# A change to a kernel

A Trainium2 kernel in raw Bass. Each change is traced through the code before it is run; then its result is given, and at the end why.

## The inputs

From the reference program:

~~~python
kernel_name = 'mk_conv_attn_hybrid_d2_conv_nchw384_r4_ec6125'
~~~

The reference program's inputs, by name, type and shape:

~~~text
x: float32 [16, 96, 16, 16]
L0_conv_weight_coord: float32 [1, 4, 2]
L0_conv_radius: float32 [1, 4, 1, 1]
L0_conv_weights: float32 [1, 96, 4]
L1_attn_w_attn: float32 [96, 288]
L1_attn_w_proj: float32 [96, 96]
L1_ffn_W1: float32 [384, 96]
L1_ffn_b1: float32 [384]
L1_ffn_W2: float32 [96, 384]
L1_ffn_b2: float32 [96]
~~~

## The kernel

This version passes the check below. Parts that the changes do not touch are left out, as marked.

~~~python
from contextlib import ExitStack
import numpy as np
import concourse.bass as bass
from concourse import mybir
F32 = mybir.dt.float32
BF16 = mybir.dt.bfloat16
ALU = mybir.AluOpType
ACT = mybir.ActivationFunctionType
AX = mybir.AxisListType
ds = bass.ds
P = 128
B, C, SIDE = 16, 96, 16
T = SIDE * SIDE
NT = T // P
HEADS = 6
HD = C // HEADS
KSIZE = 11
POINTS = 4
PAIRS = B // 2
HID = 4 * C
HC = HID // P
QGROUPS = 5
GB = B // QGROUPS
GT = GB * T
FIRST = 2 * T
SPANS = [slice(0, FIRST), slice(FIRST, GT)]
TILES = [range(0, FIRST // P), range(FIRST // P, GT // P)]
GN_GROUP = 3
W1_ROWS = HID // QGROUPS
W2_ROWS = C // QGROUPS
GN_EPS, LN_EPS, Q_EPS, QB = 1e-5, 1e-5, 1e-5, 128.0
NEG = -1e30
SLOTS = [(0, 0), (0, 1), (0, 2), (1, 0), (1, 1), (2, 0)]
KROWS = len(SLOTS) * HD
GN_COLS = [slice(0, 2), slice(2, 4), slice(4, 8), slice(8, B)]
X_LOADS = [slice(0, 2), slice(2, 4), slice(4, 8), slice(8, 12), slice(12, B)]
LN2_COLS = [slice(g * GB * NT, (g + 1) * GB * NT) for g in range(QGROUPS)]
RING = 6
FIRST_ORDER = [(5, 4, 6), (4, 5, 6, 2, 3), (1, 2, 3, 5, 6)]
def shape_constants():
    lin = np.linspace(-1.0, 1.0, KSIZE).astype(np.float32)
    pad = KSIZE // 2
    row = np.arange(P)
    ix, o = row % SIDE, np.arange(SIDE)
    dx = ix[:, None] - o[None] + pad
    gx = np.where((dx >= 0) & (dx < KSIZE), lin[np.clip(dx, 0, KSIZE - 1)], np.float32(1e30))
    gy = []
    for half in range(NT):
        iy = half * (P // SIDE) + row // SIDE
        dy = iy[:, None] - o[None] + pad
        gy.append(np.where((dy >= 0) & (dy < KSIZE), lin[np.clip(KSIZE - 1 - dy, 0, KSIZE - 1)], np.float32(1e30)))
    inv = (1.0 / np.float32(10000.0) ** (np.arange(0, HD, 2, dtype=np.float32) / np.float32(HD))).astype(np.float32)
    ang = np.repeat(np.arange(T, dtype=np.float32)[:, None] * inv[None], 2, axis=1)
    sign = np.where(np.arange(HD) % 2 == 0, -1.0, 1.0).astype(np.float32)
    lay = lambda t: np.tile(t.reshape(NT, P, 1, HD), (1, 1, 2 * HEADS, 1)).transpose(1, 0, 2, 3).reshape(P, -1)
    parts = [gx, gy[0], gy[1], lay(np.cos(ang)), lay(np.sin(ang) * sign)]
    return np.ascontiguousarray(np.concatenate([a.astype(np.float32) for a in parts], axis=1))
N_GRID = SIDE + NT * SIDE
N_ROPE = NT * 2 * C
O_COS, O_SIN = N_GRID, N_GRID + N_ROPE
N_CONST = N_GRID + 2 * N_ROPE
def build(nc, x, x_tok, cone_row, conv_w, w_attn, w_proj, w1, b1, w2, b2, const, out):
    x_v = x.rearrange("b c h w -> c b (h w)")
    out_v = out.rearrange("b c h w -> c b (h w)")
    with ExitStack() as ctx:
        def sb(name, shape, dt=F32):
            return ctx.enter_context(nc.sbuf_tensor(name, shape, dt))
        def sem(name):
            return ctx.enter_context(nc.semaphore(name))
        xn_ring = sb("xn_ring", [C, 2, 2, T])
        tok = sb("tok", [P, B, NT, C])
        xs_ring = sb("xs_ring", [P, 2, POINTS, NT, 2, C])
        toep = sb("toep", [P, POINTS, NT, SIDE, SIDE])
        cst = sb("cst", [P, N_CONST])
        cone_bc = sb("cone_bc", [P, POINTS * 3])
        same = sb("same", [C, C])
        cw_bc = sb("cw_bc", [P, POINTS, C])
        grid_t = sb("grid_t", [P, POINTS, N_GRID])
# ... lines 79 to 88 left out
        gn_mv = sb("gn_mv", [C, B, 2])
        gn_tmp = sb("gn_tmp", [C, 3, B])
        gn_mean = sb("gn_mean", [C, B])
# ... lines 92 to 125 left out
        w1_b = sb("w1_b", [C + 1, HID])
        w2_b = sb("w2_b", [P, HC, C])
        w_sum = sb("w_sum", [P, 2, QGROUPS])
        w_mean = sb("w_mean", [P, 2, QGROUPS])
        b2_s = sb("b2_s", [C, 1])
# ... lines 131 to 150 left out
        bank = ctx.enter_context(nc.psum_tensor("bank", [P, 8, 512], F32))
        s_xall = [sem(f"s_xall{i}") for i in range(len(X_LOADS))]
        s_cone_row = sem("s_cone_row")
        s_offsets = sem("s_offsets")
        s_xs0 = sem("s_xs0")
        s_weights = sem("s_weights")
        s_xtok = [sem(f"s_xtok{i}") for i in range(4)]
# ... lines 158 to 165 left out
        s_cw = sem("s_cw")
# ... lines 167 to 172 left out
        s_gsq = sem("s_gsq")
# ... lines 174 to 178 left out
        s_toep = sem("s_toep")
# ... lines 180 to 182 left out
        s_gnsteps = sem("s_gnsteps")
# ... lines 184 to 191 left out
        s_xnt = sem("s_xnt")
        s_xs = sem("s_xs")
        s_cv = sem("s_cv")
# ... lines 195 to 269 left out
        def gn_sums(k, moment):
            first = GN_COLS[k].start + B * moment
            n = GN_COLS[k].stop - GN_COLS[k].start
            return bank[0:C, 4, first:first + n]
        def load_x_all(eng, k):
            eng.dma_start(x_all[:, X_LOADS[k], :], x_v[:, X_LOADS[k], :]).then_inc(s_xall[k], 16)
        def x2_bank(g, part):
            return {(0, 0): 0, (0, 1): 1, (1, 0): 2, (1, 1): 1}.get((g, part), 7)
        def wait(eng, semaphore, count):
            if isinstance(count, int) and count <= 0:
                return
            eng.wait_ge(semaphore, count)
        def run(step, start, last):
            for n in range(start, last):
                step(0, n)
        @block.sync
        def _(sp):
            load_x_all(sp, 0)
            sp.dma_start(cw_bc[:].rearrange("p k c -> p (k c)"), conv_w.broadcast_to([P, POINTS * C])).then_inc(s_cw, 16)
            sp.dma_start(wa[:], w_attn).then_inc(s_wa, 16)
            def load_tokens(k):
                sp.dma_start(tok[:, 4 * k:4 * k + 4, :, :], x_tok[:, 4 * k:4 * k + 4, :, :]).then_inc(s_xtok[k], 16)
            load_x_all(sp, 3)
            load_tokens(0)
            sp.wait_ge(s_ones16, 1)
            sp.dma_start(stack[KROWS:KROWS + 1, :, :, 1, :].rearrange("o r h n -> o (r h) n"), ones16[:]
                         ).then_inc(s_kones, 16)
            sp.dma_start(cst[:, O_COS:N_CONST], const[:, O_COS:N_CONST]).then_inc(s_ropet, 16)
            for k in range(1, 4):
                load_tokens(k)
            sp.dma_start(wp[:], w_proj).then_inc(s_weights, 16)
            sp.wait_ge(s_xn, PAIRS)
            def stack_image(b):
                slot = b % RING
                sp.wait_ge(s_p0, b + 1)
                sp.wait_ge(s_p1, b + 1)
                sp.wait_ge(s_p2, b + 1)
                wait(sp, s_sk, HEADS * (b - RING + 1))
                for r, (kp, qp) in enumerate(SLOTS):
                    q_part = parts[0:C, ds((b * 6 + qp) * T, T)]
                    src = bass.AP(q_part.tensor, q_part.offset, [q_part.ap[0], [(3 + kp - qp) * T, 2], [1, T]])
                    dst = stack[r * HD:(r + 1) * HD, slot, :, :, :].rearrange("d h s n -> d (h s n)")
                    sp.dma_start(dst, src).then_inc(s_stack[slot], 16)
            def max_row(b):
                slot = b % RING
                sp.wait_ge(s_mtc, b + 1)
                for t in range(NT):
                    sp.dma_start(stack[KROWS:KROWS + 1, slot, :, 0, t * P:(t + 1) * P],
                                 nmax_t[t * HEADS:(t + 1) * HEADS, b % 2, :]).then_inc(s_mrow[slot], 16)
            for b in range(RING):
                stack_image(b)
            max_row(0)
            max_row(1)
            for b in range(2, B):
                max_row(b)
                if b + RING - 2 < B:
                    stack_image(b + RING - 2)
            def store(g, batches, cols):
                n = batches.stop - batches.start
                sp.dma_start(out_v[:, batches, :], out_ring[:, g % 2, cols].rearrange("c (b n) -> c b n", b=n)
                             ).then_inc(s_store[g % 2], 16)
            for g in range(QGROUPS - 1):
                if g == QGROUPS - 2:
                    sp.wait_ge(s_last, 1)
                    sp.dma_start(out_v[:, B - 1, :], last_out).then_inc(s_last_store, 16)
                sp.wait_ge(s_out, 2 * (g + 1))
                store(g, slice(g * GB, (g + 1) * GB), slice(0, GT))
            g = QGROUPS - 1
            sp.wait_ge(s_out, 2 * g + 1)
            store(g, slice(g * GB, g * GB + FIRST // T), SPANS[0])
            sp.wait_ge(s_out, 2 * g + 2)
            store(g, slice(g * GB + FIRST // T, (g + 1) * GB), SPANS[1])
            sp.wait_ge(s_store[0], 16 * 4)
            sp.wait_ge(s_store[1], 16 * 2)
            sp.wait_ge(s_last_store, 16)
        @block.gpsimd
        def _(pool):
# ... lines 347 to 361 left out
            nc.gpsimd.affine_select(out=mask[:], in_=mask[:], compare_op=ALU.is_ge, fill=NEG, base=0,
                                    pattern=[[-1, P]], channel_multiplier=1)
            nc.gpsimd.memset(ones16[:], 1.0).then_inc(s_ones16, 1)
            nc.gpsimd.memset(clip_at[:, 0:1], QB - Q_EPS)
            nc.gpsimd.memset(clip_at[:, 1:2], -(QB - Q_EPS))
            nc.gpsimd.memset(ones[:], 1.0).then_inc(s_setup, 1)
            def gn_rstds(k):
                cols = GN_COLS[k]
                pool.wait_ge(s_gvar, k + 1)
                nc.gpsimd.tensor_tensor(gn_rstd[:, cols], gn_tmp[:, 2, cols], mhalf[0:C, cols],
                                        ALU.pow).then_inc(s_grstd, 1)
            pool.wait_ge(s_cone_row, 16)
            pool.wait_ge(s_offsets, 16)
            at = cone_bc[:, 0:2 * POINTS].rearrange("p (q k) -> p q k", k=2)
            for k, cols in enumerate((slice(0, SIDE), slice(SIDE, N_GRID))):
                n = cols.stop - cols.start
                last = nc.gpsimd.tensor_tensor(
                    grid_t[:, :, cols], cst[:, cols].unsqueeze(1).broadcast_to([P, POINTS, n]),
                    at[:, :, k].unsqueeze(2).broadcast_to([P, POINTS, n]), ALU.subtract)
            last.then_inc(s_grid, 1)
            pool.wait_ge(s_grid, 1)
            nc.gpsimd.tensor_scalar(grid_n[:], grid_t[:], -1.0, None, ALU.mult).then_inc(s_grid, 1)
            gn_rstds(0)
            nc.gpsimd.memset(v_ring[:], 1.0).then_inc(s_vones, 1)
            gn_rstds(1)
            gn_rstds(2)
            def sines(i, n0, u):
                b = 2 * (n0 + 2 * i) + u
                wait(pool, s_qk, b + 1)
                wait(pool, s_rope, b - 1)
                swapped = qk_ring[:, u, :].rearrange("p (n t) -> p n t", t=2)[:, :, ::-1]
                nc.gpsimd.tensor_tensor(rs_ring[:, u, :].rearrange("p (n t) -> p n t", t=2), swapped,
                                        cst[:, O_SIN:O_SIN + N_ROPE].rearrange("p (n t) -> p n t", t=2),
                                        ALU.mult).then_inc(s_rsin, 1)
            def third(i, n0, u):
                b = 2 * (n0 + 2 * i) + u
                wait(pool, s_p1, b + 1)
                nc.gpsimd.tensor_tensor(parts_v[:, ds(2 * b, 2), 2, :], rest_ring[:, u], parts_v[:, ds(2 * b, 2), 1, :],
                                        ALU.subtract).then_inc(s_p2, 1)
            def ln_rstds(i, n0):
                wait(pool, s_lnvar, n0 + 2 * i + 1)
                nc.gpsimd.tensor_tensor(ln_rstd[:, n0 % 2, :], ln_var[:, n0 % 2, :], mhalf[:, 0:4],
                                        ALU.pow).then_inc(s_lnrstd, 1)
# ... lines 405 to 470 left out
            def limit_part(g):
                pool.wait_ge(s_sc2, g + 1)
                y = y2_ring[:, g % 2, SPANS[1]]
                lo, hi = lim2[0:C, g % 2, 2:3], lim2[0:C, g % 2, 1:2]
                nc.gpsimd.tensor_scalar(y, y, hi, lo, ALU.min, ALU.max).then_inc(s_clip2b, 1)
            second_rstd(3)
            second_norm(3)
# ... lines 478 to 482 left out
                limit_part(g)
        @block.scalar
        def _(act):
            act.dma_start(cone_bc[:], cone_row.broadcast_to([P, POINTS * 3])).then_inc(s_cone_row, 16)
            act.dma_start(cst[:, 0:N_GRID], const[:, 0:N_GRID]).then_inc(s_offsets, 16)
            load_x_all(act, 1)
            load_x_all(act, 2)
            load_x_all(act, 4)
            act.dma_start(w1_b[0:C, :], w1).then_inc(s_weights, 16)
            act.dma_start(w2_b[:], w2).then_inc(s_weights, 16)
            act.dma_start(w1_b[C:C + 1, :], b1.rearrange("(o c) -> o c", o=1)).then_inc(s_weights, 16)
            act.dma_start(b2_s[:], b2.rearrange("(c o) -> c o", o=1), allow_slow_non_contiguous=True).then_inc(s_weights, 16)
            def normalise(i, n0):
                j, s = n0 + 2 * i, n0 % 2
                wait(act, s_xnt, j - 1)
                for u in range(2):
                    b = 2 * j + u
                    last = nc.scalar.activation(xn_ring[:, s, u, :],
                                                x_all[:, ds(b, 1), :].rearrange("c o n -> c (o n)"), ACT.Identity,
                                                bias=gn_shift[:, ds(b, 1)], scale=gn_rstd[:, ds(b, 1)])
                last.then_inc(s_xn, 1)
            def cone_relu(p):
                act.wait_ge(s_cone, p + 1)
                m = toep[:, p].rearrange("p t y x -> p (t y x)")
                nc.scalar.activation(m, m, ACT.Relu).then_inc(s_toep, 1)
            def qkv_out(i, n0, u):
                b = 2 * (n0 + 2 * i) + u
# ... lines 510 to 520 left out
            def second_cast(i, n0, u):
                b = 2 * (n0 + 2 * i) + u
                wait(act, s_rest, b + 1)
                nc.scalar.copy(parts_v[:, ds(2 * b, 2), 1, :], rest_ring[:, u]).then_inc(s_p1, 1)
# ... lines 525 to 561 left out
            normalise(0, 0)
            cone_relu(0)
            cone_relu(1)
            act.wait_ge(s_gshift, 2)
            normalise(0, 1)
            cone_relu(2)
            cone_relu(3)
            act.wait_ge(s_wac, 1)
            nc.scalar.copy(wa[:], bank[0:C, 6, 0:3 * C]).then_inc(s_wacopy, 1)
            act.wait_ge(s_gshift, 3)
# ... lines 572 to 589 left out
            def values(b):
                nc.scalar.copy(v_ring[:, b % 2, :, :, 0:HD].rearrange("p t h d -> p (t h) d"),
                               v_all[:, b, :, :].rearrange("p t (h d) -> p (t h) d", d=HD)).then_inc(s_v, 1)
            def sums_out(b):
                act.wait_ge(s_pv, b + 1)
                wait(act, s_otr, b - 1)
                nc.scalar.copy(o_ring[:, b % 2, :], bank[0:C, 7, :]).then_inc(s_o, 1)
# ... lines 597 to 688 left out
        def _(dve):
# ... lines 690 to 695 left out
            def gn_stats(batches):
                for b in batches:
                    for k in range(len(X_LOADS)):
                        if b == X_LOADS[k].start:
                            dve.wait_ge(s_xall[k], 16)
                    nc.vector.bn_stats(gn_st[:, b, :], x_all[:, b, :]).then_inc(s_gst, 1)
            def gn_channels(k):
                cols = GN_COLS[k]
                for b in range(cols.start, cols.stop):
                    dve.wait_ge(s_gst, b + 1)
                    last = nc.vector.bn_aggr(gn_mv[:, b, :], gn_st[:, b, :])
                last.then_inc(s_gmv, 1)
            def gn_means(k):
                cols = GN_COLS[k]
                dve.wait_ge(s_gps, 2 * k + 1)
                nc.vector.tensor_scalar(gn_mean[:, cols], gn_sums(k, 0), 1.0 / GN_GROUP, None,
                                        ALU.mult).then_inc(s_gnsteps, 1)
                dve.wait_ge(s_gnsteps, 3 * k + 1)
                nc.vector.tensor_tensor(gn_tmp[:, 0, cols], gn_mv[:, cols, 0], gn_mean[:, cols],
                                        ALU.subtract).then_inc(s_gnsteps, 1)
                dve.wait_ge(s_gnsteps, 3 * k + 2)
                nc.vector.tensor_tensor(gn_tmp[:, 1, cols], gn_tmp[:, 0, cols], gn_tmp[:, 0, cols],
                                        ALU.mult).then_inc(s_gnsteps, 1)
                dve.wait_ge(s_gnsteps, 3 * k + 3)
                nc.vector.tensor_tensor(gn_tmp[:, 0, cols], gn_tmp[:, 1, cols], gn_mv[:, cols, 1],
                                        ALU.add).then_inc(s_gsq, 1)
            def gn_vars(k):
                cols = GN_COLS[k]
                dve.wait_ge(s_gps, 2 * k + 2)
                nc.vector.tensor_scalar(gn_tmp[:, 2, cols], gn_sums(k, 1), 1.0 / GN_GROUP,
                                        GN_EPS, ALU.mult, ALU.add).then_inc(s_gvar, 1)
            def cone(p):
                gx = grid_t[:, p, 0:SIDE].unsqueeze(1).broadcast_to([P, NT * SIDE, SIDE])
                gy = grid_t[:, p, SIDE:N_GRID].unsqueeze(2).broadcast_to([P, NT * SIDE, SIDE])
                nc.vector.tensor_tensor(toep[:, p].rearrange("p t y x -> p (t y) x"), gx, gy,
                                        ALU.add).then_inc(s_cone, 1)
            def gn_shifts(k):
                cols = GN_COLS[k]
                dve.wait_ge(s_grstd, k + 1)
                nc.vector.scalar_tensor_tensor(gn_shift[:, cols], gn_mean[:, cols], -1.0, gn_rstd[:, cols],
                                               ALU.mult, ALU.mult).then_inc(s_gshift, 1)
            def weigh(i, n0):
                j, s = n0 + 2 * i, n0 % 2
                dve.wait_ge(s_xnt, j + 1)
                wait(dve, s_cv, j - 1)
                src = bank[:, s, 0:NT * 2 * C].rearrange("p (k c) -> p k c", c=C)
                for p in range(POINTS):
                    w = cw_bc[:, p, :].unsqueeze(1).broadcast_to([P, NT * 2, C])
                    last = nc.vector.tensor_tensor(xs_ring[:, s, p].rearrange("p t b c -> p (t b) c"), src, w, ALU.mult)
                last.then_inc(s_xs, 1)
            def weigh_first(p):
                src = bank[:, 0, 0:NT * 2 * C].rearrange("p (k c) -> p k c", c=C)
                w = cw_bc[:, p, :].unsqueeze(1).broadcast_to([P, NT * 2, C])
                nc.vector.tensor_tensor(xs_ring[:, 0, p].rearrange("p t b c -> p (t b) c"), src, w,
                                        ALU.mult).then_inc(s_xs0 if p < POINTS - 1 else s_xs, 1)
            dve.wait_ge(s_cone_row, 16)
            nc.vector.reciprocal(nrinv[:, 0, :], cone_bc[:, 2 * POINTS:3 * POINTS]).then_inc(s_rinv, 1)
            dve.wait_ge(s_rinv, 1)
            nc.vector.tensor_scalar(nrinv[:, 1, :], nrinv[:, 0, :], -1.0, None, ALU.mult).then_inc(s_rinv, 1)
            gn_stats(range(0, 2))
            gn_channels(0)
            gn_means(0)
            dve.wait_ge(s_grid, 2)
            nc.vector.tensor_tensor(grid_t[:], grid_t[:], grid_n[:], ALU.max).then_inc(s_grid, 1)
            dve.wait_ge(s_rinv, 2)
            dve.wait_ge(s_grid, 3)
            nc.vector.tensor_tensor(grid_t[:], grid_t[:], nrinv[:, 1, :].unsqueeze(2).broadcast_to(
                [P, POINTS, N_GRID]), ALU.mult).then_inc(s_grid, 1)
            gn_vars(0)
            gn_stats(range(2, 4))
            gn_channels(1)
            dve.wait_ge(s_grid, 4)
            nc.vector.tensor_scalar(grid_t[:, :, SIDE:N_GRID], grid_t[:, :, SIDE:N_GRID], 1.0, None,
                                    ALU.add).then_inc(s_grid, 1)
            gn_means(1)
            gn_shifts(0)
            dve.wait_ge(s_grid, 5)
            cone(0)
            gn_vars(1)
            cone(1)
            dve.wait_ge(s_cw, 16)
            dve.wait_ge(s_xnt, 1)
            weigh_first(0)
            gn_shifts(1)
            weigh_first(1)
            cone(2)
            weigh_first(2)
            cone(3)
            weigh_first(3)
            gn_stats(range(4, 8))
            gn_channels(2)
            weigh(0, 1)
            gn_means(2)
            gn_stats(range(8, 10))
            gn_vars(2)
            gn_stats(range(10, 12))
            gn_shifts(2)
            def cosines(i, n0, u):
                b = 2 * (n0 + 2 * i) + u
                dve.wait_ge(s_qk, b + 1)
                wait(dve, s_rope, b - 1)
                nc.vector.tensor_tensor(rc_ring[:, u, :], qk_ring[:, u, :], cst[:, O_COS:O_COS + N_ROPE],
                                        ALU.mult).then_inc(s_rcos, 1)
            def second_parts(i, n0, u):
                b = 2 * (n0 + 2 * i) + u
                dve.wait_ge(s_p0, b + 1)
                wait(dve, s_p2, b - 1)
                nc.vector.tensor_tensor(rest_ring[:, u], bank[0:C, 7, :].rearrange("c (s n) -> c s n", s=2),
                                        parts_v[:, ds(2 * b, 2), 0, :], ALU.subtract).then_inc(s_rest, 1)
            def add_conv(i, n0):
                q = n0 + 2 * i
                if q % 2 == 0:
                    dve.wait_ge(s_xtok[q // 2], 16)
                dve.wait_ge(s_cv, q + 1)
                t_q = tok[:, ds(2 * q, 2), :, :]
                src = bank[:, 2 + n0 % 2, 0:NT * 2 * C].rearrange("p (t b c) -> p b t c", t=NT, b=2)
                if q == 0:
                    nc.vector.tensor_tensor(tok[:, 0:2, 0, :], bank[:, 2, 0:2 * C].rearrange("p (b c) -> p b c", b=2),
                                            tok[:, 0:2, 0, :], ALU.add)
                    t_q = tok[:, 0:2, 1, :]
                    src = bank[:, 5, 0:2 * C].rearrange("p (b c) -> p b c", b=2)
                nc.vector.tensor_tensor(t_q, src, t_q, ALU.add).then_inc(s_tok, 1)
            def ln_stats(i, n0):
                q, s = n0 + 2 * i, n0 % 2
                wait(dve, s_tok, q + 1)
                for t in range(4):
                    last = nc.vector.bn_stats(ln_st[:, s, t, :], tok[:, ds(2 * q + t // 2, 1), t % 2, :]
                                              .rearrange("p o c -> p (o c)"))
                last.then_inc(s_lnst, 1)
                wait(dve, s_lnst, q + 1)
                for t in range(4):
                    last = nc.vector.bn_aggr(ln_mv[:, s, t, :], ln_st[:, s, t, :])
                last.then_inc(s_lnmv, 1)
                dve.wait_ge(s_lnmv, q + 1)
                nc.vector.tensor_scalar(ln_var[:, s, :], ln_mv[:, s, :, 1], LN_EPS, None, ALU.add).then_inc(s_lnvar, 1)
# ... lines 831 to 999 left out
            def hidden_partial(g):
                dve.wait_ge(s_am1, g + 1)
                nc.vector.tensor_reduce(gmax1[:, 0:1], amax1[:, 0:6 if g == 0 else 5], op=ALU.max, axis=AX.X).then_inc(s_gm1, 1)
# ... lines 1003 to 1037 left out
            def output_max(g, part):
                dve.wait_ge(s_y2, 2 * g + part + 1)
                return nc.vector.tensor_reduce(amax2[0:C, part:part + 1], y2_ring[:, g % 2, SPANS[part]],
                                               op=ALU.max, axis=AX.X, apply_absolute_value=True)
            def output_partial(g):
                dve.wait_ge(s_am2, g + 1)
                nc.vector.tensor_reduce(gmax2[0:C, 0:1], amax2[0:C, :], op=ALU.max, axis=AX.X).then_inc(s_gm2, 1)
            def output_top(g):
                dve.wait_ge(s_row2, g + 1)
                nc.vector.tensor_reduce(top2[:], bank[0:1, 6 if g < QGROUPS - 2 else 7, 0:C], op=ALU.max, axis=AX.X).then_inc(s_top2, 1)
            def output_bounds(g):
                dve.wait_ge(s_all2, g + 1)
                bounds(C, bank[0:C, 6 if g < QGROUPS - 2 else 7, 0:1], gmax2[0:C, :], lim2[0:C, g % 2, :],
                       (s_bd2, s_sc2), g + 1)
            def limit_last(g):
                y = y2_ring[:, g % 2, SPANS[0]]
                dve.wait_ge(s_sc2, g + 1)
                lo, hi = lim2[0:C, g % 2, 2:3], lim2[0:C, g % 2, 1:2]
                nc.vector.tensor_scalar(y, y, hi, lo, ALU.min, ALU.max).then_inc(s_clip2, 1)
            def scaled_output(g, part):
                if g >= QGROUPS - 2 and part == 1:
                    dve.wait_ge(s_clip2b, g - QGROUPS + 3)
                else:
                    dve.wait_ge(s_clip2, g + 1)
                dve.wait_ge(s_t2t, g + 1)
                wait(dve, s_store[g % 2], 16 * (g // 2))
                cols = SPANS[part]
                n = cols.stop - cols.start
                if g == QGROUPS - 1:
                    t = bank[0:C, 2 + part, 0:n]
                elif g == QGROUPS - 2:
                    t = bank[0:C, part, 0:n]
                else:
                    t = bank[0:C, 7, :] if part == 0 else bank[0:C, 6, T:2 * T]
                nc.vector.scalar_tensor_tensor(out_ring[:, g % 2, cols], y2_ring[:, g % 2, cols], lim2[0:C, g % 2, 0:1], t,
                                               ALU.mult, ALU.add).then_inc(s_out, 1)
# ... lines 1074 to 1123 left out
            output_top(f)
            output_max(g, 0)
            output_bounds(f)
            limit_last(f)
            output_max(g, 1).then_inc(s_am2, 1)
            output_partial(g)
            scaled_output(f, 0)
            output_top(g)
            scaled_output(f, 1)
            output_bounds(g)
            limit_last(g)
            scaled_output(g, 0)
            scaled_output(g, 1)
        @block.tensor
        def _(pe):
            def gn_mean_sums(k):
                cols = GN_COLS[k]
                pe.wait_ge(s_gmv, k + 1)
                nc.tensor.matmul(gn_sums(k, 0), same[:], gn_mv[:, cols, 0], start=True, stop=True).then_inc(s_gps, 1)
            def gn_var_sums(k):
                cols = GN_COLS[k]
                pe.wait_ge(s_gsq, k + 1)
                nc.tensor.matmul(gn_sums(k, 1), same[:], gn_tmp[:, 0, cols],
                                 start=True, stop=True).then_inc(s_gps, 1)
            def warm_up(count):
                for k in range(count):
                    nc.tensor.matmul(bank[:, 7, 0:P], ident[:], ident[:], start=True, stop=True)
            pe.wait_ge(s_ident, 1)
            warm_up(8)
            pe.wait_ge(s_same, 2)
            gn_mean_sums(0)
            warm_up(1)
            gn_var_sums(0)
            warm_up(2)
            gn_mean_sums(1)
            warm_up(1)
            gn_var_sums(1)
            warm_up(1)
            def transpose_pair(i, n0):
                j, s = n0 + 2 * i, n0 % 2
                pe.wait_ge(s_xn, j + 1)
                wait(pe, s_xs, j - 1)
                for t in range(NT):
                    for u in range(2):
                        k = 2 * t + u
                        last = nc.tensor.transpose(bank[:, s, k * C:(k + 1) * C], xn_ring[:, s, u, t * P:(t + 1) * P],
                                                   ident[0:C, 0:C])
                last.then_inc(s_xnt, 1)
            def convolve(i, n0, t, k):
                s = n0 % 2
                dst = bank[:, 2 + s, t * 2 * C:(t + 1) * 2 * C]
                for p in range(POINTS):
                    w = toep[:, p, k].rearrange("p y x -> p (y x)")[:, t * P:(t + 1) * P]
                    last = nc.tensor.matmul(dst, w, xs_ring[:, s, p, k].rearrange("p b c -> p (b c)"),
                                            start=(k == 0 and p == 0), stop=(k == NT - 1 and p == POINTS - 1))
                return last
            def transpose_qk(i, n0, u):
                b = 2 * (n0 + 2 * i) + u
                pe.wait_ge(s_rope, b + 1)
                wait(pe, s_rest, b)
                for side in range(2):
                    for t in range(NT):
                        last = nc.tensor.transpose(bank[0:C, 7, side * T + t * P:side * T + (t + 1) * P],
                                                   qr_ring[:, u, (2 * t + side) * C:(2 * t + side + 1) * C], ident[:])
                last.then_inc(s_qkt, 1)
            def project_qkv(i, n0, u):
                b = 2 * (n0 + 2 * i) + u
                if u == 0:
                    pe.wait_ge(s_lt, n0 + 2 * i + 1)
                wait(pe, s_qk, b)
                wait(pe, s_vc, b)
                for t in range(NT):
                    last = nc.tensor.matmul(bank[:, 5 + t, 0:3 * C],
                                            lt_ring[:, n0 % 2, (2 * u + t) * P:(2 * u + t + 1) * P], wa[:],
                                            start=True, stop=True)
                last.then_inc(s_qkv, 1)
            def transpose_ln(i, n0):
                pe.wait_ge(s_xl, n0 + 2 * i + 1)
                wait(pe, s_lt, n0 + 2 * i)
                for t in range(4):
                    last = nc.tensor.transpose(bank[0:C, 4, t * P:(t + 1) * P], xl_ring[:, n0 % 2, t, :], ident[:])
                last.then_inc(s_xlt, 1)
            def weight_sums():
                pe.wait_ge(s_wsum, 2)
                nc.tensor.matmul(bank[0:C, 6, 0:QGROUPS], ones[0:C, 0:C], w_sum[0:C, 0, :], start=True, stop=True)
                nc.tensor.matmul(bank[:, 6, QGROUPS:2 * QGROUPS], ones[:], w_sum[:, 1, :], start=True,
                                 stop=True).then_inc(s_wps, 1)
            transpose_pair(0, 0)
            pe.wait_ge(s_wa, 16)
            pe.wait_ge(s_centre, 1)
            nc.tensor.matmul(bank[0:C, 6, 0:3 * C], centre[:], wa[:], start=True, stop=True).then_inc(s_wac, 1)
            def step_a(i, n0):
                j = n0 + 2 * i
                pe.wait_ge(s_xs, j + 1)
                wait(pe, s_tok, j - 1)
                convolve(i, n0, 0, 0)
                if n0 == 1:
                    gn_mean_sums(2)
                    convolve(i, n0, 0, 1)
                    gn_var_sums(2)
                    convolve(i, n0, 1, 0)
                    transpose_pair(i, n0 + 1)
                    convolve(i, n0, 1, 1).then_inc(s_cv, 1)
                    transpose_ln(i, n0 - 1)
                    return
                if n0 == 2:
                    pe.wait_ge(s_lt, 1)
                    gn_mean_sums(3)
# ... lines 1232 to 1244 left out
                if n0 == 2:
                    transpose_qk(i, n0 - 2, 0)
                    convolve(i, n0, 1, 1).then_inc(s_cv, 1)
                    pe.wait_ge(s_gvar, 4)
                    transpose_ln(i, n0 - 1)
                else:
                    transpose_ln(i, n0 - 1)
                    convolve(i, n0, 1, 1).then_inc(s_cv, 1)
                transpose_qk(i, n0 - 2, 1)
                project_qkv(i, n0 - 1, 0)
            def convolve_first(p):
                pe.wait_ge(s_toep, p + 1)
                pe.wait_ge(*((s_xs0, p + 1) if p < POINTS - 1 else (s_xs, 1)))
                for t in range(NT):
                    for k in range(NT):
                        w = toep[:, p, k].rearrange("p y x -> p (y x)")[:, t * P:(t + 1) * P]
                        last = nc.tensor.matmul(bank[:, 2 + 3 * t, 0:2 * C], w,
                                                xs_ring[:, 0, p, k].rearrange("p b c -> p (b c)"),
                                                start=(p == 0 and k == 0),
                                                stop=(p == POINTS - 1 and k == NT - 1))
                return last
            convolve_first(0)
            convolve_first(1)
            transpose_pair(0, 1)
            convolve_first(2)
            convolve_first(3).then_inc(s_cv, 1)
            run(step_a, 1, PAIRS - 1)
            def scores_q(b, g):
                slot = b % RING
                if g == 0:
                    pe.wait_ge(s_stack[slot], 16 * len(SLOTS) * (b // RING + 1))
                wait(pe, s_max, 2 * b + g)
                for h in range(3 * g, 3 * g + 3):
                    if h == 2 and b in (1, 2):
                        pe.wait_ge(s_mtc, b)
                    for t in range(NT):
                        first, size = t * P, (t + 1) * P
                        nc.tensor.matmul(bank[:, h % 3, first:first + size],
                                         stack[0:KROWS, slot, h, 0, t * P:(t + 1) * P],
                                         stack[0:KROWS, slot, h, 1, 0:size], start=True, stop=False)
                        last = nc.tensor.matmul(bank[:, h % 3, first + t * P:first + size], ident16[:], mask16[:],
                                                start=False, stop=True)
                    last.then_inc(s_sq, 1)
# ... lines 1288 to 1489 left out
            def second_product(g, part, k):
                if k == 0:
                    wait(pe, s_y2, 2 * (g - 1) + part + 1)
                    if part == 1:
                        wait(pe, s_out, 2 * min(g, QGROUPS - 2))
                if g < QGROUPS - 1:
                    pe.wait_ge(s_h, 2 * g + (part + 1 if g else 2))
                else:
                    pe.wait_ge(s_h, 2 * g + (1, 2, 3, 4, 4, 5)[HC * part + k])
                n = SPANS[part].stop - SPANS[part].start
                m = nc.tensor.matmul(bank[0:C, 5 + part, 0:n], w2_b[:, k, :], h_ring[:, g % 2, k, SPANS[part]],
                                     start=(k == 0), stop=(k == HC - 1))
                if k == HC - 1:
                    m.then_inc(s_f2, 1)
            def residual(g):
                if g < QGROUPS - 2:
                    pe.wait_ge(s_x2c, 2 * min(g + 3, QGROUPS))
                    pe.wait_ge(s_y2, 2 * (g + 1))
                    wait(pe, s_out, 2 * g)
                elif g == QGROUPS - 2:
                    pe.wait_ge(s_clip1, 2 * (QGROUPS - 1) + 2)
                else:
                    pe.wait_ge(s_clip1, 2 * g + 4)
                for part in range(2):
                    for i, k in enumerate(TILES[part]):
                        if g < QGROUPS - 2:
                            dst = bank[0:C, 7 - part, part * T + i * P:part * T + (i + 1) * P]
                        else:
                            dst = bank[0:C, 2 * (g - QGROUPS + 2) + part, i * P:(i + 1) * P]
                        last = nc.tensor.transpose(dst, tok[:, GB * g + k // NT, k % NT, :], ident[:])
                last.then_inc(s_t2t, 1)
            def output_row(g):
                pe.wait_ge(s_gm2, g + 1)
                if g == QGROUPS - 2:
                    pe.wait_ge(s_x2c, 2 * QGROUPS)
                    pe.wait_ge(s_out, 2 * g)
                elif g == QGROUPS - 1:
                    pe.wait_ge(s_bd2, g)
                nc.tensor.transpose(bank[0:1, 6 if g < QGROUPS - 2 else 7, 0:C], gmax2[0:C, 0:1], ident[0:C, 0:C]).then_inc(s_row2, 1)
            def output_all(g):
                pe.wait_ge(s_top2, g + 1)
                nc.tensor.matmul(bank[0:C, 6 if g < QGROUPS - 2 else 7, 0:1], ones[0:1, 0:C], top2[:], start=True,
                                 stop=True).then_inc(s_all2, 1)
# ... lines 1533 to 1574 left out
            for k in range(HC):
                second_product(g, 0, k)
            residual(g - 1)
            second_product(g, 1, 0)
            second_product(g, 1, 1)
            output_row(g - 1)
            second_product(g, 1, 2)
            residual(g)
            output_all(g - 1)
            pe.wait_ge(s_clip1, 2 * g + 5)
            for t in range(NT):
                last = nc.tensor.transpose(bank[0:C, 4, t * P:(t + 1) * P], tok[:, B - 1, t, :], ident[:])
            last.then_inc(s_t2last, 1)
            output_row(g)
            output_all(g)
LAYOUTS = {
    "cone_row": lambda i: np.concatenate([i["L0_conv_weight_coord"].reshape(1, 2 * POINTS),
                                          i["L0_conv_radius"].reshape(1, POINTS)], axis=1),
    "x_tok": lambda i: i["x"].reshape(B, C, NT, P).transpose(3, 0, 2, 1),
    "L0_conv_weights": lambda i: i["L0_conv_weights"].transpose(0, 2, 1).reshape(1, POINTS * C),
    "L1_ffn_W1": lambda i: i["L1_ffn_W1"].transpose(1, 0),
    "L1_ffn_W2": lambda i: i["L1_ffn_W2"].reshape(C, HC, P).transpose(2, 1, 0),
}
_INS = ["x", "x_tok", "cone_row", "L0_conv_weights", "L1_attn_w_attn", "L1_attn_w_proj",
        "L1_ffn_W1", "L1_ffn_b1", "L1_ffn_W2", "L1_ffn_b2"]
def kernel(**inputs):
    import numpy as _np
    import concourse.bacc as _bacc
    from concourse import mybir as _mybir
    from concourse.bass_utils import run_bass_kernel_spmd as _run
    nc = _bacc.Bacc("TRN2", target_bir_lowering=False, num_devices=1)
    arrays, args = {}, []
    for name in _INS:
        a = _np.ascontiguousarray(LAYOUTS[name](inputs) if name in LAYOUTS else inputs[name])
        arrays[f"in_{name}"] = a
        args.append(nc.dram_tensor(f"in_{name}", a.shape, _mybir.dt.from_np(a.dtype), kind="ExternalInput").ap())
    table = shape_constants()
    arrays["in_const"] = table
    args.append(nc.dram_tensor("in_const", table.shape, _mybir.dt.float32, kind="ExternalInput").ap())
    args.append(nc.dram_tensor("out_0", (B, C, SIDE, SIDE), _mybir.dt.float32, kind="ExternalOutput").ap())
    build(nc, *args)
    r = _run(nc, [arrays], core_ids=[0])
    return r.results[0]["out_0"]
~~~

## The check

Each version is built for the chip and then run in the instruction-level simulator with its race detector on. The run must end, and the outputs must be finite and agree with the reference within bounds. A version can fail by a data race, a semaphore race, a deadlock, NaN or inf, wrong values, a read of memory that it has not written, or a refusal by the build. The simulator fills memory that was never written with NaN and refuses most reads of bytes that still belong to an earlier tile. The race detector takes semaphore waits and drains, with what follows from them, as order. Queue order serves between TensorE's matmuls and transposes, except in the row-tile case below; on another engine it does not order a compute instruction's write after an earlier compute instruction's read, whatever the distance. It also counts as data races, when nothing orders them, two engines on one PSUM bank and 32-partition quadrant, reads included; two matmuls from different row tiles of one tiling mode into one bank and quadrant; and two Pool instructions in which different Q7 cores both read or both write the same 16 partitions, the cores being counted from each operand's start partition. A wait on an engine's compute instruction covers its earlier compute instructions. Most reads of SBUF or PSUM bytes last written under another tensor's name are refused, padding included.

## Change 1, to the kernel above

~~~diff
--- before.py
+++ after.py
@@ -59,7 +59,7 @@
 N_ROPE = NT * 2 * C
 O_COS, O_SIN = N_GRID, N_GRID + N_ROPE
 N_CONST = N_GRID + 2 * N_ROPE
-def build(nc, x, x_tok, cone_row, conv_w, w_attn, w_proj, w1, b1, w2, b2, const, out):
+def build(nc, x, x_tok, cone_in, conv_w, w_attn, w_proj, w1, b1, w2, b2, const, out):
     x_v = x.rearrange("b c h w -> c b (h w)")
     out_v = out.rearrange("b c h w -> c b (h w)")
     with ExitStack() as ctx:
@@ -72,7 +72,8 @@
         xs_ring = sb("xs_ring", [P, 2, POINTS, NT, 2, C])
         toep = sb("toep", [P, POINTS, NT, SIDE, SIDE])
         cst = sb("cst", [P, N_CONST])
-        cone_bc = sb("cone_bc", [P, POINTS * 3])
+        cone_tab = sb("cone_tab", [P, N_GRID + POINTS * 3])
+        cone_bc = cone_tab[:, N_GRID:N_GRID + POINTS * 3]
         same = sb("same", [C, C])
         cw_bc = sb("cw_bc", [P, POINTS, C])
         grid_t = sb("grid_t", [P, POINTS, N_GRID])
@@ -151,7 +152,6 @@
         bank = ctx.enter_context(nc.psum_tensor("bank", [P, 8, 512], F32))
         s_xall = [sem(f"s_xall{i}") for i in range(len(X_LOADS))]
         s_cone_row = sem("s_cone_row")
-        s_offsets = sem("s_offsets")
         s_xs0 = sem("s_xs0")
         s_weights = sem("s_weights")
         s_xtok = [sem(f"s_xtok{i}") for i in range(4)]
@@ -298,6 +298,10 @@
             for k in range(1, 4):
                 load_tokens(k)
             sp.dma_start(wp[:], w_proj).then_inc(s_weights, 16)
+            sp.dma_start(w1_b[0:C, :], w1).then_inc(s_weights, 16)
+            sp.dma_start(w2_b[:], w2).then_inc(s_weights, 16)
+            sp.dma_start(w1_b[C:C + 1, :], b1.rearrange("(o c) -> o c", o=1)).then_inc(s_weights, 16)
+            sp.dma_start(b2_s[:], b2.rearrange("(c o) -> c o", o=1), allow_slow_non_contiguous=True).then_inc(s_weights, 16)
             sp.wait_ge(s_xn, PAIRS)
             def stack_image(b):
                 slot = b % RING
@@ -371,19 +375,31 @@
                 nc.gpsimd.tensor_tensor(gn_rstd[:, cols], gn_tmp[:, 2, cols], mhalf[0:C, cols],
                                         ALU.pow).then_inc(s_grstd, 1)
             pool.wait_ge(s_cone_row, 16)
-            pool.wait_ge(s_offsets, 16)
             at = cone_bc[:, 0:2 * POINTS].rearrange("p (q k) -> p q k", k=2)
             for k, cols in enumerate((slice(0, SIDE), slice(SIDE, N_GRID))):
                 n = cols.stop - cols.start
                 last = nc.gpsimd.tensor_tensor(
-                    grid_t[:, :, cols], cst[:, cols].unsqueeze(1).broadcast_to([P, POINTS, n]),
+                    grid_t[:, :, cols], cone_tab[:, cols].unsqueeze(1).broadcast_to([P, POINTS, n]),
                     at[:, :, k].unsqueeze(2).broadcast_to([P, POINTS, n]), ALU.subtract)
             last.then_inc(s_grid, 1)
             pool.wait_ge(s_grid, 1)
             nc.gpsimd.tensor_scalar(grid_n[:], grid_t[:], -1.0, None, ALU.mult).then_inc(s_grid, 1)
             gn_rstds(0)
+            def gn_steps(k):
+                cols = GN_COLS[k]
+                pool.wait_ge(s_gnsteps, 3 * k + 1)
+                nc.gpsimd.tensor_tensor(gn_tmp[:, 0, cols], gn_mv[:, cols, 0], gn_mean[:, cols],
+                                        ALU.subtract).then_inc(s_gnsteps, 1)
+                pool.wait_ge(s_gnsteps, 3 * k + 2)
+                nc.gpsimd.tensor_tensor(gn_tmp[:, 1, cols], gn_tmp[:, 0, cols], gn_tmp[:, 0, cols],
+                                        ALU.mult).then_inc(s_gnsteps, 1)
+                pool.wait_ge(s_gnsteps, 3 * k + 3)
+                nc.gpsimd.tensor_tensor(gn_tmp[:, 0, cols], gn_tmp[:, 1, cols], gn_mv[:, cols, 1],
+                                        ALU.add).then_inc(s_gsq, 1)
+            gn_steps(1)
+            gn_rstds(1)
             nc.gpsimd.memset(v_ring[:], 1.0).then_inc(s_vones, 1)
-            gn_rstds(1)
+            gn_steps(2)
             gn_rstds(2)
             def sines(i, n0, u):
                 b = 2 * (n0 + 2 * i) + u
@@ -483,15 +499,10 @@
                 limit_part(g)
         @block.scalar
         def _(act):
-            act.dma_start(cone_bc[:], cone_row.broadcast_to([P, POINTS * 3])).then_inc(s_cone_row, 16)
-            act.dma_start(cst[:, 0:N_GRID], const[:, 0:N_GRID]).then_inc(s_offsets, 16)
+            act.dma_start(cone_tab[:], cone_in).then_inc(s_cone_row, 16)
             load_x_all(act, 1)
             load_x_all(act, 2)
             load_x_all(act, 4)
-            act.dma_start(w1_b[0:C, :], w1).then_inc(s_weights, 16)
-            act.dma_start(w2_b[:], w2).then_inc(s_weights, 16)
-            act.dma_start(w1_b[C:C + 1, :], b1.rearrange("(o c) -> o c", o=1)).then_inc(s_weights, 16)
-            act.dma_start(b2_s[:], b2.rearrange("(c o) -> c o", o=1), allow_slow_non_contiguous=True).then_inc(s_weights, 16)
             def normalise(i, n0):
                 j, s = n0 + 2 * i, n0 % 2
                 wait(act, s_xnt, j - 1)
@@ -562,10 +573,10 @@
             normalise(0, 0)
             cone_relu(0)
             cone_relu(1)
+            cone_relu(2)
+            cone_relu(3)
             act.wait_ge(s_gshift, 2)
             normalise(0, 1)
-            cone_relu(2)
-            cone_relu(3)
             act.wait_ge(s_wac, 1)
             nc.scalar.copy(wa[:], bank[0:C, 6, 0:3 * C]).then_inc(s_wacopy, 1)
             act.wait_ge(s_gshift, 3)
@@ -710,6 +721,8 @@
                 dve.wait_ge(s_gps, 2 * k + 1)
                 nc.vector.tensor_scalar(gn_mean[:, cols], gn_sums(k, 0), 1.0 / GN_GROUP, None,
                                         ALU.mult).then_inc(s_gnsteps, 1)
+                if k in (1, 2):
+                    return
                 dve.wait_ge(s_gnsteps, 3 * k + 1)
                 nc.vector.tensor_tensor(gn_tmp[:, 0, cols], gn_mv[:, cols, 0], gn_mean[:, cols],
                                         ALU.subtract).then_inc(s_gnsteps, 1)
@@ -743,10 +756,12 @@
                     w = cw_bc[:, p, :].unsqueeze(1).broadcast_to([P, NT * 2, C])
                     last = nc.vector.tensor_tensor(xs_ring[:, s, p].rearrange("p t b c -> p (t b) c"), src, w, ALU.mult)
                 last.then_inc(s_xs, 1)
-            def weigh_first(p):
-                src = bank[:, 0, 0:NT * 2 * C].rearrange("p (k c) -> p k c", c=C)
+            def weigh_point(j, p):
+                if p == 0:
+                    dve.wait_ge(s_xnt, j + 1)
+                src = bank[:, j, 0:NT * 2 * C].rearrange("p (k c) -> p k c", c=C)
                 w = cw_bc[:, p, :].unsqueeze(1).broadcast_to([P, NT * 2, C])
-                nc.vector.tensor_tensor(xs_ring[:, 0, p].rearrange("p t b c -> p (t b) c"), src, w,
+                nc.vector.tensor_tensor(xs_ring[:, j, p].rearrange("p t b c -> p (t b) c"), src, w,
                                         ALU.mult).then_inc(s_xs0 if p < POINTS - 1 else s_xs, 1)
             dve.wait_ge(s_cone_row, 16)
             nc.vector.reciprocal(nrinv[:, 0, :], cone_bc[:, 2 * POINTS:3 * POINTS]).then_inc(s_rinv, 1)
@@ -755,41 +770,43 @@
             gn_stats(range(0, 2))
             gn_channels(0)
             gn_means(0)
+            gn_vars(0)
             dve.wait_ge(s_grid, 2)
             nc.vector.tensor_tensor(grid_t[:], grid_t[:], grid_n[:], ALU.max).then_inc(s_grid, 1)
             dve.wait_ge(s_rinv, 2)
             dve.wait_ge(s_grid, 3)
             nc.vector.tensor_tensor(grid_t[:], grid_t[:], nrinv[:, 1, :].unsqueeze(2).broadcast_to(
                 [P, POINTS, N_GRID]), ALU.mult).then_inc(s_grid, 1)
-            gn_vars(0)
-            gn_stats(range(2, 4))
-            gn_channels(1)
             dve.wait_ge(s_grid, 4)
             nc.vector.tensor_scalar(grid_t[:, :, SIDE:N_GRID], grid_t[:, :, SIDE:N_GRID], 1.0, None,
                                     ALU.add).then_inc(s_grid, 1)
-            gn_means(1)
             gn_shifts(0)
             dve.wait_ge(s_grid, 5)
             cone(0)
+            gn_stats(range(2, 4))
+            gn_channels(1)
+            dve.wait_ge(s_cw, 16)
+            weigh_point(0, 0)
+            cone(1)
+            gn_means(1)
+            weigh_point(0, 1)
+            cone(2)
+            weigh_point(0, 2)
             gn_vars(1)
-            cone(1)
-            dve.wait_ge(s_cw, 16)
-            dve.wait_ge(s_xnt, 1)
-            weigh_first(0)
+            cone(3)
+            weigh_point(0, 3)
+            gn_stats(range(4, 6))
             gn_shifts(1)
-            weigh_first(1)
-            cone(2)
-            weigh_first(2)
-            cone(3)
-            weigh_first(3)
-            gn_stats(range(4, 8))
+            gn_stats(range(6, 8))
             gn_channels(2)
-            weigh(0, 1)
+            weigh_point(1, 0)
             gn_means(2)
+            for p in range(1, POINTS):
+                weigh_point(1, p)
+            gn_vars(2)
             gn_stats(range(8, 10))
-            gn_vars(2)
+            gn_shifts(2)
             gn_stats(range(10, 12))
-            gn_shifts(2)
             def cosines(i, n0, u):
                 b = 2 * (n0 + 2 * i) + u
                 dve.wait_ge(s_qk, b + 1)
@@ -809,11 +826,12 @@
                 dve.wait_ge(s_cv, q + 1)
                 t_q = tok[:, ds(2 * q, 2), :, :]
                 src = bank[:, 2 + n0 % 2, 0:NT * 2 * C].rearrange("p (t b c) -> p b t c", t=NT, b=2)
-                if q == 0:
-                    nc.vector.tensor_tensor(tok[:, 0:2, 0, :], bank[:, 2, 0:2 * C].rearrange("p (b c) -> p b c", b=2),
-                                            tok[:, 0:2, 0, :], ALU.add)
-                    t_q = tok[:, 0:2, 1, :]
-                    src = bank[:, 5, 0:2 * C].rearrange("p (b c) -> p b c", b=2)
+                if q < 2:
+                    first, second = ((2, 5), (3, 7))[q]
+                    t_q = tok[:, 2 * q:2 * q + 2, 0, :]
+                    nc.vector.tensor_tensor(t_q, bank[:, first, 0:2 * C].rearrange("p (b c) -> p b c", b=2), t_q, ALU.add)
+                    t_q = tok[:, 2 * q:2 * q + 2, 1, :]
+                    src = bank[:, second, 0:2 * C].rearrange("p (b c) -> p b c", b=2)
                 nc.vector.tensor_tensor(t_q, src, t_q, ALU.add).then_inc(s_tok, 1)
             def ln_stats(i, n0):
                 q, s = n0 + 2 * i, n0 % 2
@@ -1149,16 +1167,12 @@
                 for k in range(count):
                     nc.tensor.matmul(bank[:, 7, 0:P], ident[:], ident[:], start=True, stop=True)
             pe.wait_ge(s_ident, 1)
-            warm_up(8)
+            warm_up(14)
             pe.wait_ge(s_same, 2)
             gn_mean_sums(0)
-            warm_up(1)
+            warm_up(3)
             gn_var_sums(0)
-            warm_up(2)
-            gn_mean_sums(1)
-            warm_up(1)
-            gn_var_sums(1)
-            warm_up(1)
+            warm_up(14)
             def transpose_pair(i, n0):
                 j, s = n0 + 2 * i, n0 % 2
                 pe.wait_ge(s_xn, j + 1)
@@ -1217,15 +1231,6 @@
                 pe.wait_ge(s_xs, j + 1)
                 wait(pe, s_tok, j - 1)
                 convolve(i, n0, 0, 0)
-                if n0 == 1:
-                    gn_mean_sums(2)
-                    convolve(i, n0, 0, 1)
-                    gn_var_sums(2)
-                    convolve(i, n0, 1, 0)
-                    transpose_pair(i, n0 + 1)
-                    convolve(i, n0, 1, 1).then_inc(s_cv, 1)
-                    transpose_ln(i, n0 - 1)
-                    return
                 if n0 == 2:
                     pe.wait_ge(s_lt, 1)
                     gn_mean_sums(3)
@@ -1252,23 +1257,36 @@
                     convolve(i, n0, 1, 1).then_inc(s_cv, 1)
                 transpose_qk(i, n0 - 2, 1)
                 project_qkv(i, n0 - 1, 0)
-            def convolve_first(p):
-                pe.wait_ge(s_toep, p + 1)
-                pe.wait_ge(*((s_xs0, p + 1) if p < POINTS - 1 else (s_xs, 1)))
+            def convolve_point(j, p):
+                if j == 0:
+                    pe.wait_ge(s_toep, p + 1)
+                if p < POINTS - 1:
+                    pe.wait_ge(s_xs0, (POINTS - 1) * j + p + 1)
+                else:
+                    pe.wait_ge(s_xs, j + 1)
                 for t in range(NT):
+                    dst = bank[:, ((2, 5), (3, 7))[j][t], 0:2 * C]
                     for k in range(NT):
                         w = toep[:, p, k].rearrange("p y x -> p (y x)")[:, t * P:(t + 1) * P]
-                        last = nc.tensor.matmul(bank[:, 2 + 3 * t, 0:2 * C], w,
-                                                xs_ring[:, 0, p, k].rearrange("p b c -> p (b c)"),
-                                                start=(p == 0 and k == 0),
-                                                stop=(p == POINTS - 1 and k == NT - 1))
+                        last = nc.tensor.matmul(dst, w, xs_ring[:, j, p, k].rearrange("p b c -> p (b c)"),
+                                                start=(p == 0 and k == 0), stop=(p == POINTS - 1 and k == NT - 1))
                 return last
-            convolve_first(0)
-            convolve_first(1)
+            convolve_point(0, 0)
+            convolve_point(0, 1)
+            gn_mean_sums(1)
+            gn_var_sums(1)
+            convolve_point(0, 2)
+            convolve_point(0, 3).then_inc(s_cv, 1)
             transpose_pair(0, 1)
-            convolve_first(2)
-            convolve_first(3).then_inc(s_cv, 1)
-            run(step_a, 1, PAIRS - 1)
+            gn_mean_sums(2)
+            convolve_point(1, 0)
+            convolve_point(1, 1)
+            gn_var_sums(2)
+            convolve_point(1, 2)
+            transpose_pair(0, 2)
+            convolve_point(1, 3).then_inc(s_cv, 1)
+            transpose_ln(0, 0)
+            run(step_a, 2, PAIRS - 1)
             def scores_q(b, g):
                 slot = b % RING
                 if g == 0:
@@ -1588,14 +1606,15 @@
             output_row(g)
             output_all(g)
 LAYOUTS = {
-    "cone_row": lambda i: np.concatenate([i["L0_conv_weight_coord"].reshape(1, 2 * POINTS),
-                                          i["L0_conv_radius"].reshape(1, POINTS)], axis=1),
+    "cone_in": lambda i: np.concatenate([shape_constants()[:, 0:N_GRID], np.broadcast_to(np.concatenate(
+        [i["L0_conv_weight_coord"].reshape(1, 2 * POINTS), i["L0_conv_radius"].reshape(1, POINTS)], axis=1),
+        (P, 3 * POINTS))], axis=1),
     "x_tok": lambda i: i["x"].reshape(B, C, NT, P).transpose(3, 0, 2, 1),
     "L0_conv_weights": lambda i: i["L0_conv_weights"].transpose(0, 2, 1).reshape(1, POINTS * C),
     "L1_ffn_W1": lambda i: i["L1_ffn_W1"].transpose(1, 0),
     "L1_ffn_W2": lambda i: i["L1_ffn_W2"].reshape(C, HC, P).transpose(2, 1, 0),
 }
-_INS = ["x", "x_tok", "cone_row", "L0_conv_weights", "L1_attn_w_attn", "L1_attn_w_proj",
+_INS = ["x", "x_tok", "cone_in", "L0_conv_weights", "L1_attn_w_attn", "L1_attn_w_proj",
         "L1_ffn_W1", "L1_ffn_b1", "L1_ffn_W2", "L1_ffn_b2"]
 def kernel(**inputs):
     import numpy as _np
~~~

### Trace

1. The hunks, in order.
 - `build` renames its parameter to `cone_in`.
 - `cone_tab` is [128, 60] fp32, and `cone_bc` becomes its slice 48:60.
 - `s_offsets` is removed.
 - Four weight loads on `s_weights` move from the ACT queue to the SP queue.
 - Pool reads the grid offsets from `cone_tab`. It gains `gn_steps(1)` and `gn_steps(2)`, and `gn_rstds(1)` moves before the `v_ring` memset.
 - ACT makes one load into `cone_tab`, and `cone_relu(2)` and `cone_relu(3)` move before `normalise(0, 1)`.
 - DVE: `gn_means` returns early for k = 1 and 2, `weigh_first(p)` becomes `weigh_point(j, p)`, and the opening sequence is reordered.
 - `add_conv` reads banks (2, 5) for q = 0 and (3, 7) for q = 1.
 - PE: warm-up counts change and `gn_mean_sums(1)`/`gn_var_sums(1)` move. The n0 = 1 case of `step_a` becomes straight code with `convolve_point(j, p)`, and the loop starts at 2.
 - `LAYOUTS` and `_INS` carry `cone_in`.

2. Input table. `N_GRID` = 16 + 2*16 = 48, and 48 + 12 = 60 columns matches `cone_tab`. `np.concatenate` joins [128, 48] with [128, 12] along axis 1. `build(nc, *args)` is positional, so the rename is harmless. `cone_tab` is written whole by one DMA that adds 16 to `s_cone_row`. Pool waits `pool.wait_ge(s_cone_row, 16)` and DVE waits `dve.wait_ge(s_cone_row, 16)` before their reads. Removing `s_offsets` takes its only printed wait with it. The `cst` columns 0:48 are no longer written; their only printed reader, the Pool subtract, has moved to `cone_tab`. Growth is 240 bytes a partition, so no sum is formed.

3. Weights. `s_weights` still receives five increments of 16, in total 80: `wp` plus four. All come from SP now. The printed code shows no wait on it, because those lines are left out; the total is unchanged.

4. Can `s_gnsteps` be met by the wrong increment, now that two engines raise it? For k = 0, DVE raises it to 3. For k = 1, DVE raises it to 4 and Pool to 5 and 6, each Pool step waiting for the one before: 4, 5, 6. For k = 2 the DVE increment follows `dve.wait_ge(s_gps, 5)`. The fifth `s_gps` increment is `gn_mean_sums(2)`, which follows `gn_var_sums(1)` on PE, itself behind `pe.wait_ge(s_gsq, 2)` from Pool's last step. The increments therefore have a single order. For k = 0, 1 and 2, `s_gsq` is likewise DVE, Pool, Pool, each behind the last.

5. Data of the Pool steps. `gn_mv` and `gn_mean` for k = 1 are written by DVE before the increment that takes `s_gnsteps` to 4, and a wait on an engine's compute instruction covers its earlier compute instructions. The `gn_tmp` columns 2:4 belong only to k = 1. All these operands start at partition 0, so each Q7 core keeps its own partitions. SBUF operands only: legal for Pool, which the Trainium skill bars from PSUM.

6. Bank 4. `gn_mean_sums(1)` writes it after `s_gmv` reaches 2, which DVE raises after `gn_vars(0)` has read the bank. `gn_var_sums(1)` waits for `s_gsq` 2, which follows DVE's mean read through `s_gnsteps` 4. No conflict appears there.

7. The opening handshake, walked with values. PE's list after the warm-up is: mean 0, var 0, `transpose_pair(0, 0)`, the centre matmul, `convolve_point(0, 0)`, `convolve_point(0, 1)`, `gn_mean_sums(1)`, `gn_var_sums(1)`, `convolve_point(0, 2)`.
 DVE's list is: stats/channels/means/vars of 0, grid steps, `gn_shifts(0)`, `cone(0)`, stats 2:4, `gn_channels(1)`, `weigh_point(0, 0)`, `cone(1)`, `gn_means(1)`, `weigh_point(0, 1)`.
 - Mean 0 and var 0 leave `s_gps` = 2. DVE passes `gn_vars(0)`.
 - Pool gives `s_grid` 1 and 2, DVE 3, 4 and 5. Pool's `gn_rstds(0)` gives `s_grstd` 1, and `gn_shifts(0)` gives `s_gshift` 1.
 - ACT normalises pair 0, `s_xn` = 1, and PE transposes, `s_xnt` = 1.
 - DVE `weigh_point(0, 0)` waits `s_xnt` >= 1 and raises `s_xs0` to 1. `cone(1)` raises `s_cone` to 2, and ACT's `cone_relu(1)` raises `s_toep` to 2.
 - PE `convolve_point(0, 0)` needs `s_toep` 1 and `s_xs0` 1, and runs.

8. What does each engine need next? PE is at `convolve_point(0, 1)`: j = 0, p = 1, so `pe.wait_ge(s_xs0, (POINTS - 1) * j + p + 1)` asks for `s_xs0` >= 2. The second increment is that of `weigh_point(0, 1)`.
 DVE is at `gn_means(1)`, whose first line is `dve.wait_ge(s_gps, 2 * k + 1)`, so `s_gps` >= 3. The value is 2. The third increment is that of `gn_mean_sums(1)`, which PE's stream holds behind `convolve_point(0, 1)`.
 DVE cannot reach `weigh_point(0, 1)` before `gn_means(1)`, and PE cannot reach `gn_mean_sums(1)` before `convolve_point(0, 1)`.

9. Can anything else raise either count? `s_gps` is raised only in `gn_mean_sums` and `gn_var_sums`, both on PE. The one printed line that raises `s_xs0` is in `weigh_point`; `weigh` raises `s_xs`. The early `return` in `gn_means` for k = 1 comes after the `s_gps` wait, so it does not skip it. The old code had mean 1 in PE's stream before the first transpose, with no convolve ahead of it, so the same DVE wait was satisfiable. The circle closes with real values: `s_gps` stays 2 and `s_xs0` stays 1. Pool also stops, at `pool.wait_ge(s_gnsteps, 4)`, and ACT at `act.wait_ge(s_gshift, 2)` once its relus stall at `s_cone` 3.

10. Remaining places, briefly. `step_a(2)` has `wait(pe, s_tok, j - 1)`, which asks only for 1, while `transpose_qk(0, 0, 0)` overwrites bank 7, read by `add_conv` for q = 1. The order may come through `s_rope`, whose producer `rotate` is among the left-out lines, so it stays open. It lies after the circle in PE's stream and is never issued. Bank 3 is covered at `step_a(3)` by `s_tok` >= 2. `transpose_ln(0, 0)` in bank 4 waits for `s_xl` 1.

11. Before the stop, the new accesses (`cone_tab`, the bank 0 read after `s_xnt`, bank 2 and 5 writes, the warm-ups in bank 7 with no reader) are ordered. The mutual wait of step 8 does not depend on timing and holds on every schedule. It ranks above the open bank 7 question, which comes later. The forecast is a hang, with DVE waiting for `s_gps` 3 and PE waiting for `s_xs0` 2.

Verdict before the run: it deadlocks (chance of passing: 2 in 100).

### Result

The version deadlocked.

~~~text
DeadlockException: Deadlock detected!
simulate(): machine quiescent with 55 timeline(s) still parked — deadlock:
  core 0 I-1371: parked on SemWait { wait: SyncWait { sync_type: semaphore, id: 136, ant_name: Some("s_gps"), wait_mode: sem_ge_imm, wait_value: Some(3), wait_reg: None }, receive_overhead_ns: 7 }
  core 0 I-2377: parked on SemWait { wait: SyncWait { sync_type: semaphore, id: 106, ant_name: Some("s_xs0"), wait_mode: sem_ge_imm, wait_value: Some(2), wait_reg: None }, receive_overhead_ns: 29 }
[cut]
~~~

## Trying a fix

Step 8 of the trace found this circle. The message shows the DVE wait of `gn_means(1)` parked at `s_gps` 3 and the PE wait of `convolve_point(0, 1)` parked at `s_xs0` 2. `gn_mean_sums(1)` must come before that convolve; the rest is cut.

~~~diff
--- before.py
+++ after.py
@@ -1273,6 +1273,6 @@
                 return last
             convolve_point(0, 0)
+            gn_mean_sums(1)
             convolve_point(0, 1)
-            gn_mean_sums(1)
             gn_var_sums(1)
             convolve_point(0, 2)
~~~

`gn_mean_sums(1)` needs `s_gmv` 2, which DVE raises before `weigh_point(0, 0)`. It lifts `s_gps` to 3, so DVE reaches `weigh_point(0, 1)` and lifts `s_xs0` to 2. The variance sum then gives 4 for `gn_vars(1)`, and pair 1 finds its counts 4, 5 and 6. Bank 4 stays ordered through `s_gmv` and `s_gsq`. The main risk is bank 7, where `transpose_qk(0, 0, 0)` may meet the read of `add_conv` for q = 1, ordered only by left-out lines. Chance of passing: 77 in 100.

The patched version passed the check.

The run confirms that the order of `gn_mean_sums(1)` breaks the circle and that the left-out lines gave the check no race on bank 7; the patched version was not run on a chip. It cures the fault. Nothing is given up: `s_gmv` is 2 before the `s_xs0` 1 that `convolve_point(0, 0)` needs. Placing `gn_means(1)` after `weigh_point(0, 1)` in the DVE stream would also break it.

## Why change 1 failed

The deciding rule comes from the code: each engine issues its own stream in order, and a wait holds all that follows. Before the change, `gn_mean_sums(1)` stood ahead of `transpose_pair(0, 0)` and every convolution. A chip would hang too: the Trainium skill's "Debugging Trainium Hangs" lists an unsatisfiable set of semaphore waits as a usual cause.

The trace in hindsight. The forecast was right and for the real cause. Step 8 decided it, with both wait values as the message prints them; the counts reached, 2 and 1, come from the code.

Step 9 is false where it puts ACT "at `act.wait_ge(s_gshift, 2)` once its relus stall at `s_cone` 3". ACT stops inside `cone_relu(2)`, at `act.wait_ge(s_cone, p + 1)` = 3, since `cone(2)` follows the stuck `gn_means(1)`. The `s_gshift` wait comes later and is not reached.

Step 2 is also false in "Growth is 240 bytes a partition": 240 bytes is the size of `cone_tab`, and the old `cone_bc` of 48 bytes goes away, so the growth is 192. Nothing in the forecast rests on it.

Step 10 rested on the left-out `rotate`. Its bank 7 doubt was not reached in the failing run. The patched version keeps those lines, reaches them and passed the check, which settles nothing about a chip.

To carry over. When small matmuls are moved between steps of a PE stream whose steps wait on DVE, and the DVE order is changed too, list both streams with semaphore values. Check that each DVE wait on PE is met by a PE instruction that does not stand behind a wait which needs, directly or through another engine, a later DVE instruction.
